# A change to a kernel

A Trainium2 kernel in raw Bass. Each change is traced through the code before it is run; then its result is given, and at the end why.

## The inputs

From the reference program:

~~~python
kernel_name = 'mk_prb_d2_jaxref_r4_0341c4'
~~~

The reference program's inputs, by name, type and shape:

~~~text
L0_attn_hidden_states: float32 [1, 4096, 256]
L0_attn_c_attn_w: float32 [256, 768]
L0_attn_c_attn_b: float32 [768]
L0_attn_c_proj_w: float32 [256, 256]
L0_attn_c_proj_b: float32 [256]
L0_ffn_kernel: bfloat16 [256, 256]
L0_ffn_input_scale: float32 [1]
L0_ffn_kernel_scale: float32 [1]
L0_ffn_bias: bfloat16 [256]
L1_attn_Wqkv: float32 [256, 768]
L1_attn_Wproj: float32 [256, 256]
L1_ffn_n1_w: float32 [256]
L1_ffn_n2_w: float32 [256]
L1_ffn_wq: float32 [256, 256]
L1_ffn_wk: float32 [256, 256]
L1_ffn_wv: float32 [256, 256]
L1_ffn_wo: float32 [256, 256]
L1_ffn_qn_w: float32 [16]
L1_ffn_kn_w: float32 [16]
L1_ffn_gate_w: float32 [4, 256]
L1_ffn_e0_up: float32 [512, 256]
L1_ffn_e0_down: float32 [256, 512]
L1_ffn_e1_w1: float32 [512, 256]
L1_ffn_e1_w2: float32 [512, 256]
L1_ffn_e1_down: float32 [256, 512]
L1_ffn_e2_l1: float32 [512, 256]
L1_ffn_e2_l2: float32 [512, 512]
L1_ffn_e2_l3: float32 [512, 512]
L1_ffn_e2_l4: float32 [256, 512]
L1_ffn_e3_down: float32 [256, 256]
L1_ffn_e3_up: float32 [512, 256]
L1_ffn_e3_out: float32 [256, 512]
~~~

## The kernel

This version passes the check below. Parts that the changes do not touch are left out, as marked.

~~~python
from contextlib import ExitStack
import numpy as np
import concourse.bass as bass
from concourse import mybir
F32 = mybir.dt.float32
BF16 = mybir.dt.bfloat16
F16 = mybir.dt.float16
U32 = mybir.dt.uint32
F32R = mybir.dt.float32r
ALU = mybir.AluOpType
ACT = mybir.ActivationFunctionType
AX = mybir.AxisListType
P = 128
TOKENS, DIM = 4096, 256
HEADS, HEAD_DIM = 16, 16
STRIP = 512
STRIPS = TOKENS // STRIP
BLOCKS = STRIP // P
DC = DIM // P
GROUP = 4
GROUPS = HEADS // GROUP
GCOL = 32
# ... lines 23 to 27 left out
PAIRS = GROUP // 2
SCALE = HEAD_DIM ** -0.5
STRIDE = 8
NSTR = TOKENS // STRIDE
# ... lines 32 to 60 left out
def _build(nc, ctx, d, out):
# ... lines 62 to 73 left out
    v_d = [scratch(f"v_scratch{a}", (GROUPS, TOKENS, GROUP * GCOL)) for a in range(3)]
# ... lines 75 to 99 left out
    with ExitStack() as st1:
# ... lines 101 to 144 left out
        def embed_sp():
# ... lines 146 to 161 left out
            for s in range(STRIPS):
# ... lines 163 to 168 left out
                for g in range(GROUPS):
                    dst = v_d[0][g, s * STRIP:(s + 1) * STRIP, :].rearrange("(b p) n -> p b n", p=P)
                    sp.dma_start(dst, ves[s % 2][:, :, g * GROUP * GCOL:(g + 1) * GROUP * GCOL]).then_inc(v_stored[s % 2], 16)
# ... lines 172 to 177 left out
        def embed_pe():
# ... lines 179 to 189 left out
            for s in range(STRIPS):
                high_low = xt[s % 2]
                pe.wait_ge(xt_split, s + 1)
                for b in range(BLOCKS):
                    tok = slice(b * P, (b + 1) * P)
# ... lines 195 to 280 left out
        def embed_dve():
# ... lines 282 to 350 left out
            for s in range(STRIPS):
                vt = ves[s % 2]
                for half in range(2):
# ... lines 354 to 356 left out
                    for i in range(2):
                        b = 2 * half + i
                        dve.tensor_tensor(
                            vt[:, b, :].rearrange("p (h n) -> p h n", n=GCOL)[:, :, 0:HEAD_DIM],
# ... lines 361 to 377 left out
                    m.then_inc(part_low_set, 1)
                if s + 1 < STRIPS:
                    low(s + 1)
                for half in range(2):
                    y = ys[half]
                    dve.wait_ge(y_copied, 2 * s + half + 1)
                    chain.then(dve.tensor_tensor(y[:], y[:], bias8[:].unsqueeze(1).broadcast_to([P, 2, DIM]), ALU.add))
                    chain.settle()
                    dve.wait_ge(based, s + 1)
                    x_half = xs[s % 3][:, 2 * half:2 * half + 2, :]
                    dve.tensor_tensor(x_half, x_half, y[:], ALU.add).then_inc(summed, 1)
                if s + 1 < STRIPS:
                    quantise(s + 1)
        def embed_pool():
            pool.memset(ones[:], 1.0).then_inc(ones_filled, 1)
            for tile in ves:
                pool.memset(tile[:], 1.0).then_inc(ones_set, 1)
            def base(s):
                pool.wait_ge(normed, s + 1)
                x = xs[s % 3]
                for b in range(BLOCKS):
                    m = pool.tensor_tensor(x[:, b, :], x[:, b, :], bproj[:], ALU.add)
                m.then_inc(based, 1)
            pool.wait_ge(weights_in, 7 * 16)
            base(0)
            for s in range(STRIPS):
                if s + 1 < STRIPS:
                    base(s + 1)
        embed_sp()
        embed_pe()
        embed_act()
        embed_dve()
        embed_pool()
        stage_end([(gemm8_done, 2 * STRIPS), (y_copied, 2 * STRIPS), (summed, 2 * STRIPS), (part_low_set, 2 * STRIPS), (ones_stored, 16),
                   (v_stored[0], 64 * 4), (v_stored[1], 64 * 4), (parts_stored, 32 * STRIPS),
                   (base_stored[0], 16 * 3), (base_stored[1], 16 * 3), (base_stored[2], 16 * 2)])
    queries_in, ao_stored = [sem(f"queries_in{i}") for i in range(8)], [sem(f"aos_stored{i}") for i in range(2)]
    pv_copied, negated = sem("pv_copied"), sem("negated")
    def attend(jobs, stage, splits, past):
        sparse = jobs == (0,)
        held = 4 if sparse else 8
        groups = [(a, g) for a in jobs for g in range(GROUPS)]
        units = [(a, g, j if n % 2 == 0 else STRIPS - 1 - j) for n, (a, g) in enumerate(groups) for j in range(STRIPS)]
        sizes = [NSTR // P + 1 if sparse else BLOCKS * (j + 1) for _, _, j in units]
        ends = list(np.cumsum(sizes).tolist())
        total = ends[-1]
        def tiles_of(n):
            j = units[n][2]
            if sparse:
                return [("strided", 2 * i + odd, b) for i in range(PAIRS) for b in range(BLOCKS) for odd in range(2)] + [
                    ("local", odd, b) for b in range(0, BLOCKS, 2) for odd in range(2)]
            return [(kc, 2 * i + odd, b) for kc in range(j + 1) for i in range(PAIRS) for b in range(BLOCKS) for odd in range(2)]
        def lead(n):
            if sparse:
                return sizes[0] + 2
            if n >= len(units) - STRIPS:
                return sizes[n] + 4
            return min(max(sizes) + 4, 10 + int((2 * BLOCKS * (ends[n] - sizes[n])) ** 0.5))
        order = []
        ahead = [(n, t) for n in range(len(units)) for t in tiles_of(n)]
        at = 0
        def emit_tiles(goal):
            nonlocal at
            while at < min(goal, len(ahead)):
                n, tile = ahead[at]
                first_tile = at == 0 or ahead[at - 1][0] != n
                if first_tile:
                    order.append(("queries", n + 1, None))
                order.append(("tile", n, tile))
                of_unit = at - 4 * (ends[n] - sizes[n])
                if of_unit == 5 and n >= 1:
                    order.append(("hand", n - 1, None))
                at += 1
                if at == 4 * ends[n]:
                    order.append(("negate", n, None))
                    if n == len(units) - 1:
                        order.append(("hand", n, None))
        for n in range(len(units)):
            emit_tiles(4 * (ends[n] - sizes[n] + lead(n)))
            emit_tiles(4 * ends[n] + 6)
# ... lines 458 to 473 stand in the diff
            if kind in ("tile", "hand", "out"):
                side_at[kind, n, what] = len(side_at)
        with ExitStack() as st:
            keys_in, values_in, str_in = ([sem(f"{k}_{stage}_in{i}") for i in range(2)] for k in ("keys", "values", "strided"))
            first_keys_in = sem(f"first_keys_{stage}_in")
            masks_in, bias_set = sem(f"masks_{stage}_in"), sem(f"after_bias_{stage}_set")
            side_filled, side_freed = sem(f"side_filled_{stage}"), sem(f"side_freed_{stage}")
            scored, exp_done, weighed = (sem(f"{k}_{stage}") for k in ("scored", "exp_done", "weighed"))
            split_done = sem(f"split_{stage}")
            compacted = sem("strided_keys_set") if sparse else None
            keys = [sbuf(st, f"keys_{stage}_{i}", [P, PAIRS, TOKENS], F32R) for i in range(2)]
            values = [sbuf(st, f"values_{stage}_{i}", [P, TOKENS // P, GROUP * GCOL]) for i in range(2)]
            queries = [sbuf(st, f"queries_{stage}_{i}", [P, PAIRS, STRIP], F32R) for i in range(held)]
            probs = [sbuf(st, f"probs_{stage}_{i}", [P, 2, STRIP]) for i in range(6)]
            maxes = [sbuf(st, f"maxes_{stage}_{i}", [P, GROUP * BLOCKS, STRIPS]) for i in range(2)]
            neg = sbuf(st, f"neg_{stage}", [P, GROUP * BLOCKS])
            neg_parts = [sbuf(st, f"neg_parts_{stage}_{i}", [P, 2, MROWS, PAIRS, BLOCKS], F32R) for i in range(2)]
            neg_rows = [sbuf(st, f"neg_rows_{stage}_{i}", [MROWS * GROUP * BLOCKS, P], F32R) for i in range(2)]
            outs = [sbuf(st, f"outs_{stage}_{i}", [P, STRIP]) for i in range(2)]
            recips = [sbuf(st, f"recips_{stage}_{i}", [P, BLOCKS, GROUP]) for i in range(2)]
            aos = [sbuf(st, f"aos_{stage}_{i}", [P, BLOCKS, GROUP * HEAD_DIM]) for i in range(2)]
            masks = []
            masked_scores = [sbuf(st, f"masked_scores_{stage}_{i}", [P, STRIP]) for i in range(2)]
            if not sparse:
                causal_add = sbuf(st, "causal_add", [P, STRIP], BF16)
                eye2 = sbuf(st, "eye2_bf", [P, 2, P], BF16)
                tri_key2 = sbuf(st, "tri_key2", [P, 2, P], BF16)
                halves = [(eye2, "c_ident_bf"), (tri_key2, "c_tri_key")]
            if sparse:
                after_add = sbuf(st, "after_add", [P, 2 * NSTR - P // STRIDE], F16)
                str_keys = [sbuf(st, f"str_keys_{i}", [P, PAIRS, NSTR], F32R) for i in range(2)]
                str_values = [sbuf(st, f"str_values_{i}", [P, NSTR // P, GROUP * GCOL]) for i in range(2)]
                mask_q = sbuf(st, "mask_q", [P, P // STRIDE], F16)
                eye2 = sbuf(st, "eye2_h", [P, 2, P], F16)
                mask_k2 = sbuf(st, "mask_k2", [P, 2, 2 * P * STRIDE - STRIP], F16)
                after_bias = sbuf(st, "after_bias", [P, 1])
                tri0_q2 = sbuf(st, "tri0_q2", [P, 2, P], F16)
                tri0_k2 = sbuf(st, "tri0_k2", [P, 2, P], F16)
                masks = [(mask_q, "c_mask_q")]
                halves = [(eye2, "c_ident_h"), (mask_k2, "c_mask_k"), (tri0_q2, "c_tri0_q"), (tri0_k2, "c_tri0_k")]
            mask_loads = len(masks) + 2 * len(halves) + 4
            def load_keys(queue, group, tokens, loaded):
                a, g = groups[group]
                for odd in range(2):
                    for i, (_, part) in enumerate(TERMS):
                        src = parts_d[a][part][DIM + g * GROUP * HEAD_DIM:DIM + (g + 1) * GROUP * HEAD_DIM, tokens]
                        first_row = odd * HALF + i * HEAD_DIM
                        queue.dma_start(keys[group % 2][first_row:first_row + HEAD_DIM, :, tokens].bitcast(F32),
                                        src.rearrange("(h o e) t -> o e h t", o=2, e=HEAD_DIM)[odd]).then_inc(loaded, 16)
            def load_values(queue, group):
                a, g = groups[group]
                queue.dma_start(values[group % 2][:], v_d[a][g].rearrange("(b p) n -> p b n", p=P)).then_inc(values_in[group % 2], 16)
                if sparse:
                    queue.dma_start(str_values[group % 2][:], v_d[a][g].rearrange("(c p e) n -> p c e n", p=P, e=STRIDE)
                                    [:, :, STRIDE - 1, :]).then_inc(str_in[group % 2], 16)
            def attend_sp():
                def load_queries(n):
                    a, g, j = units[n]
                    if n >= held:
                        sp.wait_ge(weighed, ends[n - held])
                    for odd in range(2):
                        for i, (part, _) in enumerate(TERMS):
                            src = parts_d[a][part][g * GROUP * HEAD_DIM:(g + 1) * GROUP * HEAD_DIM, j * STRIP:(j + 1) * STRIP]
                            first_row = odd * HALF + i * HEAD_DIM
                            sp.dma_start(queries[n % held][first_row:first_row + HEAD_DIM, :, :].bitcast(F32),
                                         src.rearrange("(h o e) t -> o e h t", o=2, e=HEAD_DIM)[odd]).then_inc(queries_in[n % 8], 16)
                def load_split(i):
                    tiles, loaded, chunks = splits
                    src, high, _ = chunks[i]
                    if i >= 2:
                        sp.wait_ge(split_done, i - 1)
                    sp.dma_start(tiles[i % 2][:, 0:high.shape[1]], src).then_inc(loaded[i % 2], 16)
                for tile, name in masks:
                    sp.dma_start(tile[:], d[name]).then_inc(masks_in, 16)
                for tile, name in halves:
                    for odd in range(2):
                        sp.dma_start(tile[odd * HALF:(odd + 1) * HALF, :, :], d[name][:, 0:tile.shape[2]].rearrange("(a r) n -> r a n", r=HALF)).then_inc(masks_in, 16)
                for tile in keys:
                    for odd in range(2):
                        first_row = odd * HALF + TROWS
                        sp.dma_start(tile[first_row:first_row + MROWS, :, :].bitcast(F32), ones_d).then_inc(masks_in, 16)
                if sparse:
                    load_keys(sp, 0, slice(0, TOKENS), first_keys_in)
                    load_queries(0)
                else:
                    load_keys(sp, 0, slice(0, STRIP), first_keys_in)
                    load_queries(0)
                for kind, n, what in order:
# ... lines 562 to 565 left out
                    elif kind == "hand":
                        sp.wait_ge(side_freed, side_at[kind, n, what] + 1)
# ... lines 568 to 571 left out
                    elif kind == "out":
                        a, g, j = units[n]
                        sp.wait_ge(side_freed, side_at[kind, n, what] + 1)
                        cols = slice(g * GROUP * HEAD_DIM, (g + 1) * GROUP * HEAD_DIM)
                        sp.dma_start(rows_of(ao_d[a], j)[:, :, cols], aos[n % 2][:]).then_inc(ao_stored[n % 2], 16)
            def wait_keys(n):
                group = n // STRIPS
                if group == 0:
                    pe.wait_ge(first_keys_in, 96)
                    if not sparse and n >= 1:
                        pe.wait_ge(keys_in[0], 96)
                else:
                    pe.wait_ge(keys_in[group % 2], 96 * (group // 2 + (1 if group % 2 or not sparse else 0)))
            def attend_pe():
                def rows(h, n):
                    return slice(h % 2 * HALF, h % 2 * HALF + n)
                def add_masks(banks, mask, start, stop):
                    for part in range(2):
                        for odd, bank in banks:
                            own = slice(odd * HALF, (odd + 1) * HALF)
# ... lines 592 to 595 left out
                    return m
                pe.wait_ge(masks_in, 16 * mask_loads)
                for kind, n, what in order:
                    if kind not in ("tile", "hand", "out", "unit", "score", "weigh"):
                        continue
                    a, g, j = units[n]
                    k, q = keys[n // STRIPS % 2], queries[n % held]
                    v = values[n // STRIPS % 2]
                    if kind in ("tile", "hand", "out"):
                        e = side_at[kind, n, what]
                        bank = psum[:, 5 + e % 3, :]
                        if e >= 3:
                            pe.wait_ge(side_freed, e - 2)
                    if kind == "tile":
                        kc, h, b = what
                        if what == tiles_of(n)[0]:
                            pe.wait_ge(queries_in[n % 8], 128 * ((past + n) // 8) + 96)
                            wait_keys(n)
                            if sparse:
                                pe.wait_ge(compacted, 2 * (n // STRIPS + 1))
                        if kc == "strided":
                            m = pe.matmul(bank, q[rows(h, TROWS), h // 2, b * P:(b + 1) * P], str_keys[n // STRIPS % 2][rows(h, TROWS), h // 2, :],
                                          start=True, stop=True)
                        elif kc == "local":
                            add_masks([(h, bank)], tri0_q2, True, False)
                            for i in range(PAIRS):
                                for block in (b, b + 1):
                                    own, col = j * STRIP + block * P, (2 * i + block - b) * P
                                    m = pe.matmul(bank[:, col:col + P], q[rows(h, TROWS), i, block * P:(block + 1) * P],
                                                  k[rows(h, TROWS), i, own:own + P], start=False, stop=(i == PAIRS - 1 and block > b))
                        else:
                            width = (b + 1) * P if kc == j else STRIP
                            m = pe.matmul(bank[:, 0:width], q[rows(h, TROWS), h // 2, b * P:(b + 1) * P],
                                          k[rows(h, TROWS), h // 2, kc * STRIP:kc * STRIP + width], start=True, stop=True)
                        m.then_inc(side_filled, 1)
                    elif kind == "hand":
                        pe.wait_ge(negated, past + n + 1)
                        pe.transpose(bank[0:MROWS * GROUP * BLOCKS, 0:P], neg_parts[n % 2][:].bitcast(F32).rearrange("p o s h b -> p (o s h b)"),
                                     ident[:]).then_inc(side_filled, 1)
                    elif kind == "out":
                        pe.wait_ge(pv_copied, past + n + 1)
                        for b in range(BLOCKS):
                            m = pe.transpose(bank[:, b * P:(b + 1) * P], outs[n % 2][:, b * P:(b + 1) * P], ident[:])
                        m.then_inc(side_filled, 1)
                    elif kind == "unit":
                        pe.wait_ge(queries_in[n % 8], 128 * ((past + n) // 8 + 1))
                    elif kind == "score":
                        m_at, c, h = what
                        i = 2 * m_at + h // 2
                        at2 = 2 * (i % 2)
                        if h % 2 == 0 and i >= 2:
                            pe.wait_ge(exp_done, i - 1)
                        if h % 2 == 0:
                            continue
                        pair = [psum[:, at2, :], psum[:, at2 + 1, :]]
                        if not sparse:
                            diagonal = c >= BLOCKS * j
                            first_col = max(0, c - BLOCKS * j) * P
                            for odd in range(2):
                                own, full = rows(odd, SROWS), pair[odd]
                                m = pe.matmul(full[:, first_col:STRIP], k[own, h // 2, c * P:(c + 1) * P], q[own, h // 2, first_col:STRIP],
                                              start=True, stop=not diagonal)
                            if diagonal:
                                m = add_masks([(odd, full[:, first_col:first_col + P]) for odd, full in enumerate(pair)], tri_key2, False, True)
                        elif c < NSTR // P:
                            before = j * STRIP - c * P * STRIDE
                            partly = -STRIP < before < P * STRIDE
                            for odd in range(2):
                                own, full = rows(odd, SROWS), pair[odd]
                                m = pe.matmul(full, str_keys[n // STRIPS % 2][own, h // 2, c * P:(c + 1) * P], q[own, h // 2, :],
                                              start=True, stop=not partly)
                            if partly:
                                m = add_masks(list(enumerate(pair)), mask_k2[:, :, before:before + STRIP], False, True)
                        else:
                            add_masks(list(enumerate(pair)), tri0_k2, True, False)
                            for b in range(BLOCKS):
                                at = j * STRIP + b * P
                                for odd, full in enumerate(pair):
                                    own = rows(odd, SROWS)
                                    m = pe.matmul(full[:, b * P:(b + 1) * P], k[own, h // 2, at:at + P], q[own, h // 2, b * P:(b + 1) * P],
# ... lines 676 to 683 stand in the diff
                            if n >= 1:
# ... lines 685 to 703 stand in the diff
                        act.wait_ge(first_keys_in, 96)
                        act.wait_ge(masks_in, 16 * mask_loads)
                    else:
                        act.wait_ge(keys_in[group % 2], 96 * (group // 2 + group % 2))
                    if group >= 2:
                        act.wait_ge(weighed, ends[STRIPS * (group - 1) - 1])
                    for odd in range(2):
                        own = slice(odd * HALF, odd * HALF + SROWS)
                        act.activation(str_keys[group % 2][own, :, :], keys[group % 2][own, :, STRIDE - 1::STRIDE].bitcast(F32),
                                       ACT.Copy).then_inc(compacted, 1)
                if sparse:
                    compact(0)
                    act.wait_ge(bias_set, 1)
                for n, (a, g, j) in enumerate(units):
                    if sparse and n % STRIPS == STRIPS - 3 and n // STRIPS + 1 < len(groups):
                        compact(n // STRIPS + 1)
                    for c in range(sizes[n]):
                        m_at = ends[n] - sizes[n] + c
                        first_col = 0 if sparse else max(0, c - BLOCKS * j) * P
                        hidden = sparse and c < NSTR // P and j * STRIP - c * P * STRIDE <= -STRIP
                        extra = {"bias": after_bias[:, 0:1]} if hidden else {}
                        for half in range(2):
                            i = 2 * m_at + half
                            at2 = 2 * (i % 2)
                            act.wait_ge(scored, i + 1)
                            if i >= 6 and half == 0:
                                act.wait_ge(weighed, m_at - 2)
                            act.activation(probs[i % 6][:, :, first_col:STRIP], psum[:, at2:at2 + 2, first_col:STRIP],
                                           ACT.Exp, scale=SCALE, **extra).then_inc(exp_done, 1)
                    act.wait_ge(weighed, ends[n])
                    if n >= 2:
                        act.wait_ge(side_filled, side_at["out", n - 2, None] + 1)
                    act.activation(outs[n % 2][:], psum[:, 4, :], ACT.Copy).then_inc(pv_copied, 1)
            def attend_dve():
                if sparse:
                    dve.memset(after_bias[:], NEG0 * SCALE).then_inc(bias_set, 1)
                    chain.then(dve.memset(after_add[:, 0:NSTR - P // STRIDE], 0.0))
                    chain.then(dve.memset(after_add[:, NSTR:], NEG0))
                    dve.wait_ge(masks_in, 16 * mask_loads)
                    chain.then(dve.tensor_copy(after_add[:, NSTR - P // STRIDE:NSTR], mask_q[:]))
                else:
                    chain.then(dve.memset(causal_add[:], 0.0))
                    chain.settle()
                    chain.then(dve.tensor_copy(causal_add[:, STRIP - P:STRIP], tri_query[:]))
                chain.settle()
                for kind, n, what in order:
                    if kind == "tile":
                        kc, h, b = what
                        a, g, j = units[n]
                        e = side_at[kind, n, what]
                        bank, mx = psum[:, 5 + e % 3, :], maxes[n % 2]
                        dve.wait_ge(side_filled, e + 1)
                        if kc in ("strided", j):
                            width, mask = STRIP, None
                            if kc == "strided":
                                first = (STRIPS * BLOCKS - 1 - BLOCKS * j - b) * P // STRIDE
                                mask = after_add[:, first:first + NSTR]
                            else:
                                width = (b + 1) * P
                                mask = causal_add[:, STRIP - width:STRIP]
                            if e >= 2:
                                dve.wait_ge(side_freed, e - 1)
                            m = dve.tensor_tensor_reduce(out=masked_scores[e % 2][:, 0:width], in0=bank[:, 0:width], in1=mask, scale=1.0, scalar=-3e38,
                                                         op0=ALU.add, op1=ALU.max,
                                                         accum_out=mx[:, h * BLOCKS + b, 0:1] if sparse else mx[:, h * BLOCKS + b, kc:kc + 1])
                        elif kc == "local":
                            m = dve.tensor_reduce(mx[:].rearrange("p (h o b) s -> p o h b s", o=2, b=BLOCKS)[:, h, :, b:b + 2, 1],
                                                  bank.rearrange("p (h b n) -> p h b n", h=PAIRS, b=2), AX.X, ALU.max)
                        else:
                            m = dve.tensor_reduce(mx[:, h * BLOCKS + b, kc:kc + 1], bank, AX.X, ALU.max)
                        m.then_inc(side_freed, 1)
                    elif kind == "negate":
                        a, g, j = units[n]
                        mx, n3 = maxes[n % 2], neg_parts[n % 2]
                        dve.wait_ge(side_freed, side_at["tile", n, tiles_of(n)[-1]] + 1)
                        if n >= 2:
                            dve.wait_ge(side_filled, side_at["hand", n - 2, None] + 1)
                        high = n3[:, :, 0].rearrange("p o h b -> p h o b")
                        low = n3[:, :, 1].rearrange("p o h b -> p h o b")
                        negs = neg[:].rearrange("p (h o b) -> p h o b", o=2, b=BLOCKS)
                        chain.then(dve.tensor_reduce(neg[:], mx[:, :, 0:2 if sparse else j + 1], AX.X, ALU.max, negate=True))
# ... lines 785 to 788 left out
                    elif kind == "hand":
                        e = side_at[kind, n, what]
# ... lines 791 to 793 left out
                        dve.tensor_copy(neg_rows[n % 2][:], psum[0:MROWS * GROUP * BLOCKS, 5 + e % 3, 0:P]).then_inc(side_freed, 1)
                    elif kind == "out":
                        e = side_at[kind, n, what]
# ... lines 797 to 803 left out
                        dve.tensor_tensor(aos[n % 2][:].rearrange("p b (h n) -> p b h n", h=GROUP), turned[:, :, :, 0:HEAD_DIM],
                                          r[:].unsqueeze(3).broadcast_to([P, BLOCKS, GROUP, HEAD_DIM]), ALU.mult).then_inc(side_freed, 1)
            def attend_pool():
                tiles, loaded, chunks = splits
                def load(group):
                    if group == 1:
                        pool.wait_ge(weighed, ends[0])
                    else:
                        pool.wait_ge(weighed, ends[STRIPS * (group - 1) - 1])
                    load_keys(pool, group, slice(0, TOKENS), keys_in[group % 2])
                    load_values(pool, group)
                if not sparse:
                    load_keys(pool, 0, slice(STRIP, TOKENS), keys_in[0])
# ... lines 817 to 831 left out
            stage_end([(side_freed, len(side_at)), (side_filled, len(side_at)), (weighed, total), (pv_copied, past + len(units)),
# ... lines 833 to 836 left out
    attend((0,), "sparse", (stage3, [sem(f"stage3_in{i}") for i in range(2)], [
# ... lines 838 to 840 left out
    with middle_early, ExitStack() as st3:
# ... lines 842 to 882 left out
        parts_order.append((STRIPS - 1, 2))
# ... lines 884 to 897 left out
        for s in range(STRIPS):
            if s + 1 < STRIPS:
                root_order += [("ln", s + 1), ("rms", s + 1)]
            if s >= 1:
                root_order.append(("heads", s - 1))
        root_order.append(("heads", STRIPS - 1))
        root_at = {who: i for i, who in enumerate(root_order)}
        def middle_sp():
# ... lines 906 to 918 left out
            def store_v(s, a):
                sp.wait_ge(v_copied, 8 * s + 4 * a)
                for g in range(GROUPS):
                    dst = v_d[a][g, s * STRIP:(s + 1) * STRIP, :].rearrange("(b p) n -> p b n", p=P)
                    sp.dma_start(dst, ves[a - 1][:, :, g * GROUP * GCOL:(g + 1) * GROUP * GCOL]).then_inc(v_stored[a - 1], 16)
# ... lines 924 to 948 left out
        def middle_pe():
# ... lines 950 to 984 left out
            def project(s, a, weight):
                xt = xts[a - 1]
                pe.wait_ge(x_split, 2 * s + a)
                for b in range(BLOCKS):
                    tok = slice(b * P, (b + 1) * P)
# ... lines 990 to 1109 left out
        def middle_dve():
# ... lines 1111 to 1191 left out
            def make_lows(s, a):
# ... lines 1193 to 1196 left out
                for half in range(2):
                    dve.wait_ge(part_high_set, 2 * k + half + 1)
                    fs = slice(2 * half, 2 * half + 2)
# ... lines 1200 to 1280 left out
    with ExitStack() as st5:
# ... lines 1282 to 1308 left out
        for name, n_in, n_out, first_col in (
                ("e0_down", HID, DIM, MASKED), ("e2_l2", HID, HID, 0), ("e1_down", HID, DIM, MASKED), ("e3_down", DIM, DIM, 0),
                ("e2_l3", HID, HID, 0), ("e3_up", DIM, HID, 0), ("e2_l4", HID, DIM, MASKED), ("e3_out", HID, DIM, MASKED)):
            late_chunks += matrix(st5, name, d["L1_ffn_" + name], n_in, n_out, first_col)
# ... lines 1313 to 1318 left out
        for name, _, _, n_out, _, gate in layers:
            first_h.append(first_h[-1] + n_out * (2 if gate else 1))
            first_g.append(first_g[-1] + n_out)
# ... lines 1322 to 1326 left out
        for s in range(STRIPS):
# ... lines 1328 to 1331 left out
            if s + 1 < STRIPS:
                o_order.append(("router", s + 1, 0))
# ... lines 1334 to 1670 left out
def shape_constants(bf16):
# ... lines 1672 to 1683 left out
    return {
# ... lines 1685 to 1690 left out
        "c_tri0_q": np.tile(key_after.T * NEG0, (1, GROUP)).astype(np.float16),
        "c_mask_q": ((STRIDE * own + STRIDE - 1 > part) * NEG0).astype(np.float16),
        "c_mask_k": ((STRIDE * part + STRIDE - 1 > ahead) * NEG0).astype(np.float16),
        "c_ones": np.ones((MROWS, GROUP, TOKENS), dtype=bf16),
# ... lines 1695 to 1718 left out
~~~

## The check

Each version is built for the chip and then run in the instruction-level simulator with its race detector on. The run must end, and the outputs must be finite and agree with the reference within bounds. A version can fail by a data race, a semaphore race, a deadlock, NaN or inf, wrong values, a read of memory that it has not written, or a refusal by the build. The simulator fills memory that was never written with NaN and refuses most reads of bytes that still belong to an earlier tile. The race detector takes semaphore waits and drains, with what follows from them, as order. Queue order serves between TensorE's matmuls and transposes, except in the row-tile case below; on another engine it does not order a compute instruction's write after an earlier compute instruction's read, whatever the distance. It also counts as data races, when nothing orders them, two engines on one PSUM bank and 32-partition quadrant, reads included; two matmuls from different row tiles of one tiling mode into one bank and quadrant; and two Pool instructions in which different Q7 cores both read or both write the same 16 partitions, the cores being counted from each operand's start partition. A wait on an engine's compute instruction covers its earlier compute instructions. Most reads of SBUF or PSUM bytes last written under another tensor's name are refused, padding included.

## Change 1, to the kernel above

~~~diff
--- before.py
+++ after.py
@@ -458,16 +458,16 @@
             order.append(("unit", n, None))
             for c in range(sizes[n]):
                 m = ends[n] - sizes[n] + c
-                emit_tiles(4 * (m + lead(n)) + 2)
-                for h in range(GROUP):
-                    order.append(("score", n, (m, c, h)))
-                    if n >= 1 and c == 1 and h == 3:
+                for half in range(2):
+                    order.append(("score", n, (m, c, 2 * half)))
+                    order.append(("score", n, (m, c, 2 * half + 1)))
+                    if n >= 1 and c == 1 and half == 1:
                         order.append(("out", n - 1, None))
-                    if h % 2 == 1:
-                        emit_tiles(4 * (m + lead(n)) + (2, 4)[h // 2])
-                if c >= 1:
-                    order.append(("weigh", n, (m - 1, c - 1)))
-            order.append(("weigh", n, (m, c)))
+                    emit_tiles(4 * (m + lead(n)) + 2 * half + 2)
+                    if c >= 1:
+                        order.append(("weigh", n, (m - 1, c - 1, half)))
+            order.append(("weigh", n, (m, c, 0)))
+            order.append(("weigh", n, (m, c, 1)))
         order.append(("out", len(units) - 1, None))
         side_at = {}
         for kind, n, what in order:
@@ -676,8 +676,8 @@
                                                   start=False, stop=(b == BLOCKS - 1))
                         m.then_inc(scored, 1)
                     else:
-                        m_at, c = what
-                        if c == 0:
+                        m_at, c, half = what
+                        if c == 0 and half == 0:
                             pe.wait_ge(values_in[n // STRIPS % 2], 16 * (n // STRIPS // 2 + 1))
                             if sparse:
                                 pe.wait_ge(str_in[n // STRIPS % 2], 16 * (n // STRIPS // 2 + 1))
@@ -685,19 +685,24 @@
                                 pe.wait_ge(pv_copied, past + n)
                         pe.wait_ge(exp_done, 2 * m_at + 2)
                         local = sparse and c == NSTR // P
-                        for b in (range(BLOCKS) if local else (None,)):
+                        first_col = max(half * STRIP // 2, 0 if sparse else (c - BLOCKS * j) * P)
+                        last_col = (half + 1) * STRIP // 2
+                        if first_col >= last_col:
+                            continue
+                        for b in (range(first_col // P, last_col // P) if local else (None,)):
                             for h in range(GROUP):
                                 own_rows = slice(h * GCOL, (h + 1) * GCOL)
                                 if local:
                                     cols, vt = slice(b * P, (b + 1) * P), v[:, BLOCKS * j + b, own_rows]
                                 elif sparse:
-                                    cols, vt = slice(0, STRIP), str_values[n // STRIPS % 2][:, c, own_rows]
+                                    cols, vt = slice(first_col, last_col), str_values[n // STRIPS % 2][:, c, own_rows]
                                 else:
-                                    cols, vt = slice(max(0, c - BLOCKS * j) * P, STRIP), v[:, c, own_rows]
+                                    cols, vt = slice(first_col, last_col), v[:, c, own_rows]
                                 m = pe.matmul(psum[own_rows, 4, cols], vt, probs[(2 * m_at + h // 2) % 6][:, h % 2, cols],
                                               start=(c == 0), stop=(c == sizes[n] - 1 and b in (None, BLOCKS - 1)),
                                               skip_group_check=True)
-                        m.then_inc(weighed, 1)
+                        if half == 1:
+                            m.then_inc(weighed, 1)
             def attend_act():
                 def compact(group):
                     if group == 0:
~~~

### Trace

1. The diff, in order.
   - Order builder: each score step becomes two halves. The leading `emit_tiles(... + 2)` moves behind the first score pair, and each `weigh` entry becomes two, tagged `half`.
   - PE weigh unpacking: `m_at, c, half`. The `values_in`, `str_in` and `pv_copied` waits sit under `c == 0 and half == 0`.
   - PE weigh body: columns of PSUM bank 4 are cut into 0:256 and 256:512, with a `continue` when a half is empty. `start=(c == 0)` is unchanged, and `weighed` rises only at `half == 1`.

2. Does the new order starve an engine? For score block m the entries are score 2m (h=0,1), tiles, weigh(m-1, half 0), score 2m+1 (h=2,3), tiles, weigh(m-1, half 1). Score i waits for `exp_done` at i-1, so score 2m+1 waits for 2m. Weigh(m-1, 0) waits for `exp_done >= 2*(m-1)+2 = 2m`. Those 2m exps need `scored >= 2m`, and scores 0..2m-1 all stand earlier in the queue. With m=1, weigh(0,0) waits for 2, and exps 0 and 1 need only scores 0 and 1. No cycle.

3. Does ACT's release still come? Exp of m waits for `weighed >= m_at - 2`. At m=3 it needs 1, given by weigh(0,1) in block 1. At m=10 it needs 8, given by weigh(7,1) in block 8. The unit tail emits both halves, so `act.wait_ge(weighed, ends[n])` is reached.

4. Can the `continue` lose an increment? With j=0 dense, c=2: half 0 gives `first_col = max(0, 256) = 256`, `last_col = 256`, so it is skipped. Half 1 gives 256:512. At c=3, half 0 gives 384 >= 256, skipped, and half 1 gives 384:512. Half 1 always has columns, since `(c - BLOCKS*j)*P` is at most 384. One `weighed` increment per m holds, with `m` bound by the matmuls just issued. The probs buffer is released by the last half-1 matmul, and the Trainium skill's TensorE page states that matmuls complete in program order, so half 0 is covered.

5. Does `out` n-1 or the accumulator handover break? At c==1, weigh(m-1, 0, half 0) now precedes `out` n-1. Its visible inner wait is `pe.wait_ge(pv_copied, past + n)`, and `out` n-1 waits for the same value. ACT issues that copy after `weighed >= ends[n-1]` and, at n-1 >= 2, after `out` n-3 is filled, all earlier work. The handover closes: no half of unit n writes bank 4 before the copy of unit n-1.

6. Is the moved `emit_tiles` harmful? It only places side tiles after two scores instead of before. `side_at` is computed from the finished order, so bank indices `5 + e % 3` and the `side_filled`/`side_freed` counts agree on PE and DVE. The score pair waits on `exp_done` only. No loop through the side tiles appears.

7. Are the operands legal? Half width is 256 fp32 at a 1024-byte offset in bank 4, inside 2 KiB. The output's start partition `h * GCOL` is 0, 32, 64 or 96. For the sparse local chunk, half 0 runs b in 0,1 and half 1 runs b in 2,3; value and probability slices match. Legal.

8. What do the start flags do to bank 4? The matmul is `pe.matmul(psum[own_rows, 4, cols], ..., start=(c == 0), ...)`. In the version before, c=0 gave one matmul per h over all 512 columns, hence one start per quadrant. Now c=0 gives two per quadrant: h=0 half 0 writes partitions 0-31, columns 0:256, start=True; later h=0 half 1 writes the same partitions, columns 256:512, start=True. The Trainium skill's PSUM page says that a first matmul clears the written bits over the whole 2 KiB bank on the quadrants it touches, leaving data in place, and that a later matmul without the flag overwrites where the bit is clear.

9. Following unit n with j=1, sparse off, quadrant 0:
   - c=0 half 0: bits cleared in bank 4, columns 0:256 hold key tile 0's sum, bits 0:256 set.
   - c=0 half 1: all bits cleared again, columns 256:512 written, only bits 256:512 set. Columns 0:256 keep data with clear bits.
   - c=1 half 0, start=False: bits 0:256 are clear, so it overwrites. Key tile 0's contribution is gone.
   - c=1 half 1: bits set, adds correctly.
   - c=2..7: add normally to both halves where written.
   Queries 0:256 of the strip thus omit the first 128 keys. Quadrants 1 to 3 behave alike, each seeing its own two starts.

10. Are any columns spared? Dense j=0: c=1 has `first_col = 128`, so columns 0:128 are never rewritten and keep key tile 0, correct. Columns 128:256 are overwritten by c=1 and lose tile 0. Sparse: c=1 covers 0:256, so strided chunk 0 is lost for half 0 of every strip; the local chunk at c=4 then adds.

11. Does this make a NaN? Values carry ones in the padding columns from `pool.memset(tile[:], 1.0)`, so numerator and denominator lose the same term. Diagonal or local keys remain, so the denominator stays positive in ordinary data. The quotient is finite but is attention over a reduced key set. For dense j=0, columns 128:256 lose 128 keys of at most 256, a large error, not rounding. `skip_group_check=True` is on the call, so a group complaint is not what stops it.

12. Weighing: steps 2 to 7 leave waits, buffers and shapes in order. Step 9 is certain on every schedule, because PE order fixes the two starts before c=1. Bank 4 is read by ACT only after `weighed`, so no race precedes it. The forecast is finite wrong attention outputs for the first half of each strip, outside the bounds.

Verdict before the run: it gives wrong values (chance of passing: 3 in 100).

### Result

The version produced NaN or inf.

~~~text
NonfiniteError: recips_dense_0 has 640 nonfinite elements, 1.953125%
~~~

## Trying a fix

Steps 8 and 9 found the fault: the second start in each quadrant of bank 4. The 640 nonfinite elements of recips_dense_0 are likely reciprocals of denominators that underflowed to zero, because the row maximum subtracted before Exp belonged to a lost key of chunk 0.

~~~diff
--- before.py
+++ after.py
@@ -700,5 +700,5 @@
                                     cols, vt = slice(first_col, last_col), v[:, c, own_rows]
                                 m = pe.matmul(psum[own_rows, 4, cols], vt, probs[(2 * m_at + h // 2) % 6][:, h % 2, cols],
-                                              start=(c == 0), stop=(c == sizes[n] - 1 and b in (None, BLOCKS - 1)),
+                                              start=(c == 0 and half == 0), stop=(c == sizes[n] - 1 and b in (None, BLOCKS - 1)),
                                               skip_group_check=True)
                         if half == 1:
~~~

Each head now starts its quadrant once per unit. The half 0 matmul clears the whole bank's bits there and sets only columns 0:256, so half 1 of chunk 0 overwrites stale data in 256:512, and chunk 1 adds to both. Half 0 of chunk 0 is never skipped. The waits and the one increment per chunk stay. The remaining risk is a fault in the reordered queue that the nonfinite stop hid, which the printed waits do not suggest. Chance of passing: 93 in 100.

The patched version passed the check.

The pass confirms that the repeated start in bank 4 caused the failure; the underflow behind the nonfinite reciprocals stays an inference, since no run printed a denominator. The patch cures the fault with one condition, adds no wait, and keeps the split halves and the new queue order, so it gives up no part of the change. The patched version was not run on a chip.

## Why change 1 failed

The Trainium skill's PSUM page decides it: a first matmul clears the written bits of the whole 2 KiB bank in the quadrants it writes, whichever columns it names. Before the change, the one c=0 matmul per head covered all 512 columns, so `start=(c == 0)` cleared nothing that was still needed. The page measured such a lost partial sum on trn2 with no error raised, so a chip would compute wrong sums too.

The trace in hindsight. Steps 8 to 10 found the cause; step 11 went wrong, and step 12 took its forecast of finite values from it. Step 11 says "Diagonal or local keys remain, so the denominator stays positive in ordinary data". That assumes a surviving key has a non-negligible exponential.

The printed code gives no such floor. `tensor_reduce(neg[:], mx[:, :, 0:2 if sparse else j + 1], AX.X, ALU.max, negate=True)` takes the maximum over every key, the dropped chunk included. The intact sum is safe because it contains the maximal key, whose term is near 1. With that key's chunk overwritten, nothing bounds the sum away from 0, and step 11 should have left a zero sum and its reciprocal open. How peaked the scores are depends on the inputs, so finite wrong values were possible as well.

To carry over. When a PSUM accumulation is split by columns, count the start matmuls per bank and 32-partition quadrant. If a softmax sum loses a term, check whether that term could hold the subtracted maximum before calling the result finite.
